# Tanh-gated attention block with routed dynamics, cross-attention and expert feed-forward

A Trainium2 kernel in raw Bass, and a series of changes to it. Each change is traced through the code, then its result is given.

The kernel runs 8 sequences of 256 tokens through a first cross-attention, a routed two-step controller, a second cross-attention and a mixture of eight experts, with every semaphore written by hand. In the attention stage PE forms scores by query, DVE reduces them to maxima, and PE transposes those maxima into PSUM so that ACT can copy them into the extra rows `qs[96:102]`. PE then forms scores by key, ACT takes their exponentials into `probs`, `weigh_values` sums the values into the two `o` banks, and DVE normalises them into `attnT` for `project` and `residual`. Pool refills the two `v_aug` slots as `pv_done` frees them. Each engine works through its own program in order, and counts on `max_done`, `maxT_ready`, `exp_done`, `pv_done`, `attn_ready` and `x1_ready` order the engines against one another.

## The inputs

The reference program's inputs, by name, type and shape:

~~~text
x: float32 [8, 256, 128]
ctx_1024: float32 [8, 256, 128]
g_xattn: float32 [2]
g_ffn: float32 [2]
L0_xattn_Wq: float32 [128, 128]
L0_xattn_bq: float32 [128]
L0_xattn_Wk: float32 [128, 128]
L0_xattn_bk: float32 [128]
L0_xattn_Wv: float32 [128, 128]
L0_xattn_bv: float32 [128]
L0_xattn_Wo: float32 [128, 128]
L0_xattn_bo: float32 [128]
L0_ffn_integration_weight: float32 [128]
L0_ffn_mu: float32 [128]
L0_ffn_router_w1: float32 [128, 32]
L0_ffn_router_b1: float32 [32]
L0_ffn_router_w2: float32 [32, 8]
L0_ffn_router_b2: float32 [8]
L0_ffn_halt_w1: float32 [128, 32]
L0_ffn_halt_b1: float32 [32]
L0_ffn_halt_w2: float32 [32, 1]
L0_ffn_halt_b2: float32 [1]
L0_ffn_expert_w1: float32 [8, 256, 64]
L0_ffn_expert_b1: float32 [8, 64]
L0_ffn_expert_w2: float32 [8, 64, 384]
L0_ffn_expert_b2: float32 [8, 384]
L0_ffn_shared_w1: float32 [256, 64]
L0_ffn_shared_b1: float32 [64]
L0_ffn_shared_w2: float32 [64, 384]
L0_ffn_shared_b2: float32 [384]
L0_ffn_shared_weight: float32 []
L0_ffn_refine_w1: float32 [128, 256]
L0_ffn_refine_b1: float32 [256]
L0_ffn_refine_w2: float32 [256, 128]
L0_ffn_refine_b2: float32 [128]
L1_ffn_Wr: float32 [128, 8]
L1_ffn_br: float32 [8]
L1_ffn_W1: float32 [8, 128, 512]
L1_ffn_b1: float32 [8, 512]
L1_ffn_W2: float32 [8, 128, 512]
L1_ffn_b2: float32 [8, 512]
L1_ffn_W3: float32 [8, 512, 128]
L1_ffn_b3: float32 [8, 128]
~~~

## The kernel

This version passes the check below. Parts that the changes do not touch are left out, as marked.

~~~python
from contextlib import ExitStack
import concourse.bass as bass
from concourse import mybir
F32 = mybir.dt.float32
F32R = mybir.dt.float32r
BF16 = mybir.dt.bfloat16
U32 = mybir.dt.uint32
U16 = mybir.dt.uint16
F8 = mybir.dt.float8e4
ALU = mybir.AluOpType
ACT = mybir.ActivationFunctionType
AX = mybir.AxisListType
B, S, D = 8, 256, 128
T = B * S
P = 128
NT = T // P
CH = 512
NC = T // CH
TC = CH // P
BC = CH // S
H, HD = 16, 8
PAIRS = H // 2
GROUPS = H // 4
ROWS = 6 * HD
EPS = 1e-5
E = 8
HID = 64
DT = 0.1
FF = 512
MT = FF // P
ONE_BF16 = 0x3F80
CAP = 40.0
class Chain:
    def __init__(self, engine, semaphore):
        self.engine, self.semaphore, self.n = engine, semaphore, 0
    def then(self, instruction):
        instruction.then_inc(self.semaphore, 1)
        self.n += 1
    def wait(self):
        self.engine.wait_ge(self.semaphore, self.n)
def flamingo(nc, a, out):
    ctx = ExitStack()
    with ctx:
        def sb(name, shape, dt=F32):
            return ctx.enter_context(nc.sbuf_tensor(name, shape, dt))
        def sem(name):
            return ctx.enter_context(nc.semaphore(name))
# ... lines 48 to 85 left out
        def sa(name, shape, dt=F32):
            return stage_a.enter_context(nc.sbuf_tensor(name, shape, dt))
# ... lines 88 to 90 left out
        wvT = sa("wvT", [P, D])
        wo = sa("wo", [P, GROUPS, D])
        qk_bias = sa("qk_bias", [P, 2])
        bv = sa("bv", [P, D])
        bo = sa("bo", [P, D])
        qk = sa("qk", [P, 2, CH])
        rest = sa("rest", [P, 2, CH])
        parts = sa("parts", [P, 2, 3, CH], BF16)
        qs = sa("qs", [P, PAIRS, T], BF16)
        ks = sa("ks", [P, PAIRS, 2, T], BF16)
        v_all = xT[:].rearrange("p (t h d) -> p t h d", h=H, d=HD)
        v_aug = sa("v_aug", [P, BC, 2, H, 32])
        probs = sa("probs", [P, 2, 4, 2, S])
        negmax = sa("negmax", [P, PAIRS, 2, 2])
        max_rest = sa("max_rest", [P, PAIRS, 2, 2])
        max_parts = sa("max_parts", [P, 2, PAIRS, 2, 3], BF16)
        sumsT = sa("sumsT", [P, CH // 32, 32])
        recip = sa("recip", [P, CH // 32])
        recips = sa("recips", [P, 2, S])
        attnT = sa("attnT", [P, BC, GROUPS, S])
        stage_a.close()
        stage_b = ExitStack()
        def sm(name, shape, dt=F32):
            return stage_b.enter_context(nc.sbuf_tensor(name, shape, dt))
        hidden = sm("hidden", [P, 2, 4, NC, CH])
        hidden_end = nc.sbuf_base
        chosen = sm("chosen", [P, 2, 4, NC, CH], F8)
        shared_h = sm("shared_h", [96, NC, CH])
        soft = sm("soft", [P, 3, 2, CH])
        v = sm("v", [P, NC, CH])
        weight = sm("weight", [P, 2, NC, CH])
        sig_g = sm("sig_g", [P, 3, CH])
        sig_a = sm("sig_a", [P, 3, CH])
        halt = sm("halt", [P, CH])
        unmasked = sm("unmasked", [P, 2, CH])
        routeT = sm("routeT", [P, NC, CH], BF16)
        w1t = sm("w1t", [P, 3, CH])
        w2t = sm("w2t", [P, 2, CH])
        hf = hidden[:].rearrange("p k j c n -> p (k j c n)")
# ... lines 130 to 142 left out
        def sc(name, shape, dt=F32):
            return stage_c.enter_context(nc.sbuf_tensor(name, shape, dt))
# ... lines 145 to 174 left out
        stacked = nc.dram_tensor("stacked", [2, D, 6, T], BF16).ap()
        bank = [ctx.enter_context(nc.psum_tensor(f"bank{i}", [P, CH], F32)) for i in range(8)]
        s1 = [(0, 1), (2, 3)]
        s2 = [bank[4], bank[5]]
        o = [bank[6], bank[7]]
# ... lines 180 to 194 left out
        parts_ready = sem("parts_ready")
        stacked_out = [sem(f"stacked_out{c}") for c in range(NC)]
        stacks_in = [sem(f"stacks_in{c}") for c in range(NC)]
        ks_zero = sem("ks_zero")
# ... lines 199 to 201 left out
        max_parts_ready = sem("max_parts_ready")
        maxT_psum = sem("maxT_psum")
        maxT_ready = sem("maxT_ready")
        s2_ready = sem("s2_ready")
        exp_done = sem("exp_done")
        pv_done = sem("pv_done")
        attn_ready = sem("attn_ready")
        y_psum = sem("y_psum")
        x1_ready = sem("x1_ready")
        dve_step = sem("dve_step")
        pool_step = sem("pool_step")
# ... lines 213 to 273 left out
        N_CONSTS = 9
        N_WEIGHTS = 23
        block = ctx.enter_context(nc.Block())
        def chunk(c):
            return slice(c * CH, (c + 1) * CH)
        def gate_use(it, c):
            return (4 + 3 * it) * c + 4 * NC * it
        @block.sync
        def _(sp):
            xv = a["x"].rearrange("(t p) f -> p t f", p=P)
            sp.dma_start(x[:, 0:TC, :], xv[:, 0:TC, :]).then_inc(x_in[0], 16)
            for dst, src in ((ident, a["ident"]), (wqT, a["wqT"]), (wkT, a["wkT"]), (wvT, a["wvT"])):
                sp.dma_start(dst[:], src).then_inc(consts_in, 16)
            sp.dma_start(ctxT[:], a["ctxT"]).then_inc(ctx_in, 16)
            for c in range(1, NC):
                sp.dma_start(x[:, c * TC:(c + 1) * TC, :], xv[:, c * TC:(c + 1) * TC, :]).then_inc(x_in[c], 16)
            for dst, src in ((rw1, "rw1"), (rw2, "rw2"), (rb1, "rb1"), (ew1, "ew1"), (eb1, "eb1"), (ew2, "ew2"), (eb2, "eb2"),
                             (choice_rows, "choice_rows"), (sw1, "sw1"), (sb1, "sb1"), (sw2, "sw2"), (sb2, "sb2"), (hw2, "hw2"),
                             (mu, "mu"), (iota24, "iota24"), (fw1, "fw1"), (fb1, "fb1"), (fw2, "fw2")):
                sp.dma_start(dst[:], a[src]).then_inc(weights_in, 16)
            for dst, src in ((rb2, "rb2"), (hb2, "hb2"), (iw, "iw"), (fb2, "fb2")):
                sp.dma_start(dst[:], a[src].partition_broadcast(P)).then_inc(weights_in, 16)
            sp.dma_start(shared_w[:, 0:1], a["shared_w"].partition_broadcast(P)).then_inc(weights_in, 16)
            for c in range(NC):
                sp.wait_ge(parts_ready, c + 1)
                pc = parts
                for s, r0, r1, lo in ((0, 0, 3, 0), (0, 3, 4, 2), (0, 4, 6, 1)):
                    sp.dma_start(stacked[s, :, r0:r1, chunk(c)], pc[:, s, lo:lo + r1 - r0, :]).then_inc(stacked_out[c], 16)
                for r0, r1, part in ((0, 3, 2), (3, 5, 1), (5, 6, 0)):
                    sp.dma_start(stacked[1, :, r0:r1, chunk(c)],
                                 pc[:, 1, part:part + 1, :].to_broadcast([P, r1 - r0, CH])).then_inc(stacked_out[c], 16)
                sp.wait_ge(stacked_out[c], 96)
                sp.wait_ge(ks_zero, c + 1)
                for h in range(2):
                    rows = slice(ROWS * h, ROWS * h + ROWS)
                    view = stacked.rearrange("s (p a d) r n -> s a (d r) p n", a=2, d=HD)
                    sp.dma_start(qs[rows, :, chunk(c)], view[0, h, :, :, chunk(c)]).then_inc(stacks_in[c], 16)
                    sp.dma_start(ks[rows, :, h, chunk(c)], view[1, h, :, :, chunk(c)]).then_inc(stacks_in[c], 16)
                    sp.dma_start(ks[96:102, :, h, chunk(c)].bitcast(U16), a["max_rows"][h].rearrange("r (p n) -> r p n", p=PAIRS)).then_inc(stacks_in[c], 16)
            sp.wait_ge(x1_ready, B)
            sp.dma_start(choice_sel.bitcast(U16), a["choice_sel"]).then_inc(selectors_in, 16)
            sp.dma_start(weight_sel, a["weight_sel"]).then_inc(selectors_in, 16)
# ... lines 316 to 318 left out
            for c in range(NC):
                sp.dma_start(ctxm[:, c * TC:(c + 1) * TC, :], cv[:, c * TC:(c + 1) * TC, :]).then_inc(ctx2_in, 16)
            for dst, src in ((wr, a["wr"]), (br, a["br"].partition_broadcast(P)), (b12, a["b12"]), (b3, a["b3"]), (iota8, a["iota8"])):
                sp.dma_start(dst[:], src).then_inc(small2_in, 16)
            for e in range(E):
                if e >= 2:
# ... lines 325 to 335 left out
        def _(pool):
# ... lines 337 to 341 left out
            def rstd_of(norm):
                for c in range(NC):
                    pool.wait_ge(stats_ready, NC * norm + c + 1)
                    r = rstd[:, c * TC:(c + 1) * TC]
                    steps.then(nc.gpsimd.tensor_scalar(r, meanvar[:, c * TC:(c + 1) * TC, 1], EPS, None, ALU.add))
                    steps.wait()
                    nc.gpsimd.tensor_tensor(r, r, minus_half[:, 0:TC], ALU.pow).then_inc(rstd_ready, 1)
# ... lines 349 to 354 left out
            for b in range(B):
                if b % BC == 0:
                    pool.wait_ge(v_ready, b // BC + 1)
                if b >= BC:
                    pool.wait_ge(pv_done, GROUPS * (b - BC + 1))
                nc.gpsimd.tensor_copy(v_aug[:, b % BC, :, :, 0:HD], v_all[:, 2 * b:2 * b + 2, :, :]).then_inc(v_aug_ready, 1)
            pool.wait_ge(weights_in, 16 * N_WEIGHTS)
            for i in range(3):
# ... lines 363 to 380 left out
            nc.gpsimd.tensor_tensor(fb2[:], fb2[:], iw[:], ALU.mult).then_inc(fb2_ready, 1)
            pool.wait_ge(x1_ready, B)
            nc.gpsimd.memset(route, 0.0).then_inc(route_zero, 1)
            rstd_of(1)
# ... lines 385 to 399 left out
            def split_weights(e):
                pool.wait_ge(w_in[e], 48)
                if e >= 2:
                    pool.wait_ge(up_psum, NC * MT * (e - 1))
                steps.then(nc.gpsimd.tensor_copy(w12_hi[:, e % 2, :, :], w12[:, e % 2, :, :]))
                steps.wait()
                nc.gpsimd.tensor_tensor(w12_lo[:, e % 2, :, :], w12[:, e % 2, :, :], w12_hi[:, e % 2, :, :].bitcast(F32),
                                        ALU.subtract).then_inc(w12_ready, 1)
# ... lines 408 to 417 left out
        def _(act):
            for dst, src in ((qk_bias, a["qk_bias"]), (gates, a["gates"]), (bv, a["bv"].partition_broadcast(P)),
                             (bo, a["bo"].partition_broadcast(P)), (wo, a["wo"])):
                act.dma_start(dst[:], src).then_inc(consts_in, 16)
            act.wait_ge(consts_in, 16 * N_CONSTS)
            nc.scalar.activation(tg[:], gates[:], ACT.Tanh).then_inc(tg_ready, 1)
            for c in range(NC):
                act.wait_ge(xT_psum, c + 1)
                nc.scalar.copy(xT[:, chunk(c)], bank[4 * (c % 2)][:]).then_inc(xT_ready, 1)
                act.wait_ge(qkv_psum, c + 1)
                if c >= 1:
                    act.wait_ge(parts_ready, c)
                    act.wait_ge(stacked_out[c - 1], 96)
                for s in range(2):
                    ps = bank[4 * (c % 2) + 1 + s]
                    nc.scalar.activation(qk[:, s, :], ps[:], ACT.Identity, bias=qk_bias[:, s:s + 1]).then_inc(qk_high, 1)
                    nc.scalar.activation(parts[:, s, 2, :], ps[:], ACT.Identity, bias=qk_bias[:, s:s + 1]).then_inc(qk_high, 1)
            for b in range(B):
                for half in range(2):
                    act.wait_ge(maxT_psum, 2 * b + half + 1)
                    src = o[half][:].bitcast(BF16)[96:102, :].rearrange("r (p n) -> r p n", n=S)
                    nc.scalar.copy(qs[96:102, 4 * half:4 * half + 4, b * S:(b + 1) * S], src).then_inc(maxT_ready, 1)
                for h in range(H):
                    g = GROUPS * b + h // 4
                    act.wait_ge(s2_ready, H * b + h + 1)
                    if h % 4 == 0 and g >= 2:
                        act.wait_ge(pv_done, g - 1)
                    nc.scalar.activation(probs[:, g % 2, h % 4, :, :], s2[h % 2][:].rearrange("p (k q) -> p k q", k=2), ACT.Exp,
                                         scale=float(HD) ** -0.5).then_inc(exp_done, 1)
            act.wait_ge(weights_in, 16 * N_WEIGHTS)
            for c in range(NC):
                act.wait_ge(xT_psum, NC + c + 1)
                nc.scalar.copy(xT[:, chunk(c)], bank[c][:]).then_inc(xT_ready, 1)
                act.wait_ge(router_psum, c + 1)
                nc.scalar.activation(router_h[:, c, :], bank[4 + c % 2][0:32, :], ACT.Gelu, bias=rb1[:, 0:1]).then_inc(router_h_ready, 1)
            nc.scalar.activation(shared_w[:, 1:2], shared_w[:, 0:1], ACT.Exp, scale=-1.0)
            act.wait_ge(gap_ready, 1)
            nc.scalar.activation(w_first, gap, ACT.Exp).then_inc(exp_gap_ready, 1)
            for c in range(NC):
                act.wait_ge(routeT32_ready, c + 1)
                nc.scalar.copy(routeT[:, c, :], routeT32[:, c, :]).then_inc(routeT_ready, 1)
            for n in range(0, 8 * NC, 2):
                k, j, c = n % 8 // 4, n % 4, n // 8
                act.wait_ge(chosen_psum, n + 1)
                nc.scalar.activation(chosen[:, k, j, c, :], bank[4 + n % 4][:], ACT.Copy, saturate=False).then_inc(chosen_ready, 1)
            for n in range(2 * NC):
                act.wait_ge(weight_psum, n + 1)
                nc.scalar.copy(weight[:, n % 2, n // 2, :], bank[n % 4][:]).then_inc(weight_ready, 1)
            steps = Chain(act, act_step)
            def gelus(it, c):
                n = NC * it + c
                for j in range(4):
                    e = 4 * n + j
                    act.wait_ge(hidden_psum, 5 * n + j + 1)
                    if e >= 2:
                        act.wait_ge(masked_first, e - 1)
                        act.wait_ge(masked_second, e - 1)
                    nc.scalar.activation(unmasked[:, e % 2, :], bank[(5 * n + j) % 2][:], ACT.Gelu, bias=eb1[:, j:j + 1]).then_inc(gelu_done, 1)
                act.wait_ge(hidden_psum, 5 * n + 5)
                nc.scalar.activation(shared_h[:, c, :], bank[(5 * n + 4) % 2][0:96, :], ACT.Gelu, bias=sb1[:, 0:1]).then_inc(gelu_done, 1)
            def softplus(it, c):
                for k in range(3):
                    u = 3 * (NC * it + c) + k
                    act.wait_ge(capped_ready, u + 1)
                    t = soft[:, k, c % 2, :]
                    steps.then(nc.scalar.activation(t, t, ACT.Exp))
                    steps.wait()
                    nc.scalar.activation(t, t, ACT.Ln, bias=1.0).then_inc(ln_done, 1)
            def sigmoids(it, c):
                n = NC * it + c
                if n:
                    act.wait_ge(state_ready, n)
                outs = [(halt, hb2[:, 0:1])] + [(sig_g[:, k, :], sb2[:, 2:3] if k == 0 else 0.0) for k in range(3)]
                if it:
                    outs += [(sig_a[:, k, :], sb2[:, 0:1] if k == 0 else 0.0) for k in range(3)]
                for i, (dst, bias) in enumerate(outs):
                    w = gate_use(it, c) + i
                    act.wait_ge(gate_psum, w + 1)
                    nc.scalar.activation(dst[:] if i == 0 else dst, bank[5 + w % 3][:], ACT.Sigmoid, bias=bias).then_inc(sigmoid_done, 1)
            for it in range(2):
                for c in range(NC):
# ... lines 499 to 505 left out
            for c in range(NC):
                for m in range(2):
                    act.wait_ge(refine_psum, 2 * c + m + 1)
                    if c >= 1 and m == 0:
                        act.wait_ge(refined_psum, c)
                    nc.scalar.activation(w2t[:, m, :], bank[m][:], ACT.Gelu, bias=fb1[:, m:m + 1]).then_inc(refine_h_ready, 1)
            for c in range(NC):
                act.wait_ge(xT_psum, 2 * NC + c + 1)
                nc.scalar.copy(xT[:, chunk(c)], bank[4 + c][:]).then_inc(xT_ready, 1)
            for b in range(B + 1):
                if b < B:
# ... lines 517 to 523 left out
                if b > 0:
                    act.wait_ge(probsT_psum, b)
                    if b >= 3:
                        act.wait_ge(fused_psum, b - 2)
                    nc.scalar.copy(probsT[:, (b - 1) % 2, :, :].rearrange("p k q -> p (k q)"), bank[2 + (b - 1) % 2][:]).then_inc(probsT_ready, 1)
            for c in range(NC):
                act.wait_ge(xT_psum, 3 * NC + c + 1)
                nc.scalar.copy(xT[:, chunk(c)], bank[c][:]).then_inc(xT_ready, 1)
            for c in range(NC):
                nc.scalar.copy(xT_hi[:, chunk(c)], bank[c][:]).then_inc(xT_hi_ready, 1)
            act.wait_ge(gap2_ready, 1)
            nc.scalar.activation(w_top[:, 1, :], gap2[:], ACT.Exp).then_inc(w2nd_ready, 1)
            for c in range(NC):
                act.wait_ge(shareT_psum, c + 1)
                nc.scalar.copy(shareT[:, c, :], bank[4 + c % 2][0:E, :]).then_inc(shareT_ready, 1)
            for n in range(E * NC * MT):
                e, m = n // (NC * MT), n % MT
# ... lines 541 to 545 left out
        def _(dve):
            steps = Chain(dve, dve_step)
            def layer_norm_stats(c):
                for t in range(c * TC, (c + 1) * TC):
                    steps.then(nc.vector.bn_stats(stats[:, t, :], x[:, t, :]))
                steps.wait()
                for t in range(c * TC, (c + 1) * TC):
                    last = nc.vector.bn_aggr(meanvar[:, t, :], stats[:, t, :])
                last.then_inc(stats_ready, 1)
            def layer_norm_apply(c, n):
                dve.wait_ge(rstd_ready, n)
                for t in range(c * TC, (c + 1) * TC):
                    last = nc.vector.tensor_scalar(xn[:, t, :], x[:, t, :], meanvar[:, t, 0:1], rstd[:, t:t + 1],
                                                   ALU.subtract, ALU.mult)
                last.then_inc(xn_ready, 1)
            for c in range(NC):
                dve.wait_ge(x_in[c], 16)
                layer_norm_stats(c)
            dve.wait_ge(consts_in, 16 * N_CONSTS)
            steps.then(nc.vector.tensor_copy(identb[:], ident[:]))
            dve.wait_ge(tg_ready, 1)
            nc.vector.tensor_scalar(bo[:], bo[:], tg[:, 0:1], None, ALU.mult).then_inc(bo_gated, 1)
            for c in range(NC):
                layer_norm_apply(c, c + 1)
            for c in range(NC):
                dve.wait_ge(qkv_psum, c + 1)
# ... lines 572 to 574 left out
                for s in range(2):
                    pc = parts[:, s]
                    dve.wait_ge(qk_high, 4 * c + 2 * s + 2)
                    steps.then(nc.vector.tensor_tensor(rest[:, s, :], qk[:, s, :], pc[:, 2, :], ALU.subtract))
# ... lines 579 to 585 left out
            def maxima(b, p):
                n = PAIRS * b + p
                dve.wait_ge(s1_ready, n + 1)
                i, j = s1[n % 2]
                for h, bk in enumerate((i, j)):
                    last = nc.vector.tensor_reduce(negmax[:, p, h, :], bank[bk][:].rearrange("p (q k) -> p q k", q=2), AX.X, ALU.max, negate=True)
                last.then_inc(max_done, 1)
            def split_maxima(b):
                dve.wait_ge(max_done, PAIRS * (b + 1))
                if b:
                    dve.wait_ge(maxT_psum, 2 * b)
                hi, mid, lo = (max_parts[:, :, :, :, i].rearrange("p q r h -> p r h q") for i in range(3))
                steps.then(nc.vector.tensor_copy(hi, negmax[:]))
                steps.wait()
                steps.then(nc.vector.tensor_tensor(max_rest[:], negmax[:], hi, ALU.subtract))
                steps.wait()
                steps.then(nc.vector.tensor_copy(mid, max_rest[:]))
                steps.wait()
                nc.vector.tensor_tensor(lo, max_rest[:], mid, ALU.subtract).then_inc(max_parts_ready, 1)
            def normalise(b, half):
                n = 2 * b + half
                dve.wait_ge(pv_done, GROUPS * b + 2 * half + 2)
                if b >= 2 and half == 0:
                    dve.wait_ge(y_psum, b - 1)
                if n:
                    dve.wait_ge(attn_ready, n)
                steps.then(nc.vector.transpose(sumsT[:].rearrange("p i r -> p (i r)"), o[half][:]))
                steps.wait()
                steps.then(nc.vector.reciprocal(recip[:], sumsT[:, :, HD]))
                steps.wait()
                steps.then(nc.vector.transpose(recips[:].rearrange("p a q -> p (a q)"), recip[:].rearrange("p (i o) -> p i o", o=1).to_broadcast([P, CH // 32, 32])))
                steps.wait()
                nc.vector.tensor_tensor(attnT[:, b % BC, 2 * half:2 * half + 2, :], o[half][:].rearrange("p (a q) -> p a q", a=2),
                                        recips[:], ALU.mult).then_inc(attn_ready, 1)
            def residual(b):
                dve.wait_ge(y_psum, b + 1)
                if b % BC == 0:
                    dve.wait_ge(xb_ready, b // BC + 1)
                xb = x[:, 2 * b:2 * b + 2, :].rearrange("p t f -> p (t f)")
                nc.vector.scalar_tensor_tensor(xb, s2[0][:, 0:2 * D], tg[:, 0:1], xb, ALU.mult, ALU.add).then_inc(x1_ready, 1)
            for p in range(PAIRS):
                maxima(0, p)
            split_maxima(0)
            for b in range(B):
                for p in range(PAIRS):
                    if p == 2 and b > 0:
                        residual(b - 1)
                    if b + 1 < B:
                        maxima(b + 1, p)
                    if p == 6:
                        normalise(b, 0)
                if b + 1 < B:
                    split_maxima(b + 1)
                normalise(b, 1)
            residual(B - 1)
            for c in range(NC):
                dve.wait_ge(x1_ready, BC * (c + 1))
                layer_norm_stats(c)
            for c in range(NC):
                layer_norm_apply(c, NC + c + 1)
            dve.wait_ge(logits_psum, 1)
            dve.wait_ge(weights_in, 16 * N_WEIGHTS)
            steps.then(nc.vector.tensor_tensor(logits, bank[6][:, 0:NT * E].rearrange("p (t e) -> p t e", e=E),
                                               rb2[:].rearrange("p (o e) -> p o e", o=1).to_broadcast([P, NT, E]), ALU.add))
            steps.wait()
            for t in range(NT):
                steps.then(nc.vector.max(top[:, t, :], logits[:, t, :]))
            steps.wait()
            for t in range(NT):
                steps.then(nc.vector.max_index(top_at[:, t, :], top[:, t, :], logits[:, t, :]))
            nc.vector.tensor_tensor(gap, top[:, :, 1], top[:, :, 0], ALU.subtract).then_inc(gap_ready, 1)
            steps.wait()
            steps.then(nc.vector.tensor_copy(top_atf, top_at[:, :, 0:2]))
            steps.wait()
            dve.wait_ge(route_zero, 1)
            for k in range(2):
                nc.vector.tensor_tensor(route[:, :, 32 * k:32 * k + 24], iota24[:].rearrange("p (o e) -> p o e", o=1).to_broadcast([P, NT, 24]),
                                        top_atf[:, :, k:k + 1].to_broadcast([P, NT, 24]), ALU.is_equal)
# ... lines 664 to 684 left out
            def mask_first(it, c):
                for j in range(4):
                    e = 4 * (NC * it + c) + j
                    dve.wait_ge(gelu_done, 5 * (NC * it + c) + j + 1)
                    nc.vector.tensor_tensor(hidden[:, 0, j, c, :], unmasked[:, e % 2, :], chosen[:, 0, j, c, :], ALU.mult).then_inc(masked_first, 1)
            def softplus(it, c):
                def capped(k):
                    u = 3 * (NC * it + c) + k
                    dve.wait_ge(soft_psum, u + 1)
                    nc.vector.tensor_scalar(soft[:, k, c % 2, :], bank[2 + u % 3][:], sb2[:, 1:2] if k == 0 else 0.0, CAP,
                                            ALU.add, ALU.min).then_inc(capped_ready, 1)
                def uncapped(k):
                    u = 3 * (NC * it + c) + k
                    dve.wait_ge(ln_done, u + 1)
                    t = soft[:, k, c % 2, :]
                    nc.vector.scalar_tensor_tensor(t, bank[2 + u % 3][:], sb2[:, 1:2] if k == 0 else 0.0, t, ALU.add, ALU.max).then_inc(soft_done, 1)
# ... lines 701 to 706 left out
            def scale_first(c):
                s = [soft[:, k, c % 2, :] for k in range(3)]
                dve.wait_ge(soft_done, 3 * c + 3)
                steps.then(nc.vector.tensor_scalar(s[0], s[0], shared_w[:, 2:3], None, ALU.mult))
                steps.then(nc.vector.tensor_tensor(s[1], s[1], weight[:, 0, c, :], ALU.mult))
                steps.then(nc.vector.tensor_tensor(s[2], s[2], weight[:, 1, c, :], ALU.mult))
# ... lines 713 to 736 left out
            def scale_second(c):
                dve.wait_ge(soft_done, 3 * (NC + c) + 3)
                for k in range(3):
                    sk = soft[:, k, c % 2, :]
                    steps.then(nc.vector.scalar_tensor_tensor(sk, xT[:, chunk(c)], mu[:, 0:1], sk, ALU.subtract, ALU.mult))
# ... lines 742 to 782 left out
            for c in range(NC):
                dve.wait_ge(x2_ready, c + 1)
                layer_norm_stats(c)
            for c in range(NC):
                layer_norm_apply(c, 2 * NC + c + 1)
            def fuse(b):
                dve.wait_ge(exp2_done, b + 1)
                steps.then(nc.vector.reciprocal(sums2[:, b, :], sums2[:, b, :]))
                steps.wait()
                steps.then(nc.vector.tensor_scalar(sums2[:, b, :], sums2[:, b, :], tg[:, 1:2], None, ALU.mult))
                steps.wait()
                dve.wait_ge(fused_psum, b + 1)
                for q in range(2):
                    xt = x[:, 2 * b + q, :]
                    last = nc.vector.scalar_tensor_tensor(xt, bank[4 + b % 2][:, q * D:(q + 1) * D], sums2[:, b, q:q + 1], xt, ALU.mult, ALU.add)
                last.then_inc(x3_ready, 1)
# ... lines 799 to 805 left out
            for c in range(NC):
                dve.wait_ge(x3_ready, BC * (c + 1))
                layer_norm_stats(c)
            for c in range(NC):
                layer_norm_apply(c, 3 * NC + c + 1)
            dve.wait_ge(small2_in, 16 * 5)
            dve.wait_ge(logits2_psum, 1)
# ... lines 813 to 847 left out
            def add_expert(k):
                e, c = k // NC, k % NC
                dve.wait_ge(down_psum, k + 1)
                if k >= NC:
                    dve.wait_ge(added, k - NC + 1)
                for t in range(TC):
                    xt = x[:, c * TC + t, :]
                    last = nc.vector.scalar_tensor_tensor(xt, bank[4 + k % 2][:, t * D:(t + 1) * D], share[:, c * TC + t, e:e + 1], xt,
                                                          ALU.mult, ALU.add)
                last.then_inc(added, 1)
            for n in range(E * NC * MT):
                e, k, m = n // (NC * MT), n // MT, n % MT
                dve.wait_ge(silu_done, n + 1)
                if k >= 2 and m == 0:
                    dve.wait_ge(down_psum, k - 1)
                nc.vector.scalar_tensor_tensor(gated[:, k % 2, m, :], bank[2 * (n % 2) + 1][:], b12[:, 1, e, m:m + 1], silu_g[:, n % 2, :],
                                               ALU.add, ALU.mult).then_inc(gated_ready, 1)
                if m == 1 and k > 0:
                    add_expert(k - 1)
            add_expert(E * NC - 1)
        @block.tensor
        def _(pe):
# ... lines 870 to 882 left out
                for t in range(TC):
                    n = (c * TC + t) * P
                    nc.tensor.matmul(bk[3][:, t * D:(t + 1) * D], ctxT[:, n:n + P], wvT[:], start=True, stop=True)
                pe.wait_ge(xT_ready, c + 1)
                nc.tensor.matmul(bk[1][:], wqT[:], xT[:, chunk(c)], start=True, stop=True).then_inc(qkv_psum, 1)
            def scores_by_query(b, p):
                n = PAIRS * b + p
                if n >= 2:
                    pe.wait_ge(max_done, n - 1)
                for h in range(2):
                    for q in range(2):
                        last = nc.tensor.matmul(bank[s1[n % 2][h]][:, q * S:(q + 1) * S],
                                                qs[0:96, p, b * S + q * P:b * S + (q + 1) * P],
                                                ks[0:96, p, h, b * S:(b + 1) * S], start=True, stop=True)
                last.then_inc(s1_ready, 1)
            def transpose_maxima(b, half):
                if half == 0:
                    pe.wait_ge(max_parts_ready, b + 1)
                if b:
                    pe.wait_ge(attn_ready, 2 * (b - 1) + half + 1)
                dst = o[half][:].bitcast(BF16)
                for i in range(4):
                    for q in range(2):
                        last = nc.tensor.transpose(dst[96:102, i * S + q * P:i * S + (q + 1) * P],
                                                   max_parts[:, q, 4 * half + i, :, :].rearrange("p h r -> p (h r)"), identb[:])
                last.then_inc(maxT_psum, 1)
            def scores_by_key(b, h):
                n = H * b + h
                if n >= 2:
                    pe.wait_ge(exp_done, n - 1)
                for k in range(2):
                    last = nc.tensor.matmul(s2[h % 2][:, k * S:(k + 1) * S],
                                            ks[0:102, h // 2, h % 2, b * S + k * P:b * S + (k + 1) * P],
                                            qs[0:102, h // 2, b * S:(b + 1) * S], start=True, stop=True)
                last.then_inc(s2_ready, 1)
            def weigh_values(b, g):
                pe.wait_ge(exp_done, H * b + 4 * g + 4)
                if g % 2 == 0:
                    pe.wait_ge(maxT_ready, 2 * b + g // 2 + 1)
                for k in range(2):
                    for j in range(4):
                        last = nc.tensor.matmul(o[g // 2][32 * j:32 * j + 32, (g % 2) * S:(g % 2 + 1) * S],
                                                v_aug[:, b % BC, k, 4 * g + j, :], probs[:, g % 2, j, k, :],
                                                start=(k == 0), stop=(k == 1), skip_group_check=True)
                last.then_inc(pv_done, 1)
            def project(b):
                pe.wait_ge(attn_ready, 2 * b + 2)
                for q in range(2):
                    for g in range(GROUPS):
                        last = nc.tensor.matmul(s2[0][:, q * D:(q + 1) * D], attnT[:, b % BC, g, q * P:(q + 1) * P], wo[:, g, :],
                                                start=(g == 0), stop=(g == GROUPS - 1))
                last.then_inc(y_psum, 1)
            pe.wait_ge(qk_high, 4 * NC)
            pe.wait_ge(v_ready, NC)
            pe.wait_ge(stacks_in[0], 96)
            for p in range(PAIRS):
                scores_by_query(0, p)
            for b in range(B):
                transpose_maxima(b, 0)
                transpose_maxima(b, 1)
                if (b + 1) % BC == 0 and b + 1 < B:
                    pe.wait_ge(stacks_in[(b + 1) // BC], 96)
                pe.wait_ge(maxT_ready, 2 * b + 2)
                pe.wait_ge(v_aug_ready, b + 1)
                for h in range(H):
                    if h == 4 and b > 0:
                        pe.wait_ge(exp_done, H * b + 3)
                        project(b - 1)
                        pe.wait_ge(x1_ready, b)
                    scores_by_key(b, h)
                    if h % 2 == 1 and b + 1 < B:
                        scores_by_query(b + 1, h // 2)
                    if h % 4 == 1 and h > 4:
                        weigh_values(b, h // 4 - 1)
                weigh_values(b, GROUPS - 1)
            project(B - 1)
            pe.wait_ge(weights_in, 16 * N_WEIGHTS)
            pe.wait_ge(x1_ready, B)
            pe.wait_ge(selectors_in, 32)
            def transpose_tiles(c, src, count, norm):
                pe.wait_ge(xn_ready, NC * norm + c + 1)
                for t in range(TC):
                    last = nc.tensor.transpose(bank[c][:, t * P:(t + 1) * P], src[:, c * TC + t, :], ident[:])
                last.then_inc(count, 1)
            for c in range(NC):
                transpose_tiles(c, xn, xT_psum, 1)
            for c in range(NC):
                pe.wait_ge(xT_ready, NC + c + 1)
                if c >= 2:
                    pe.wait_ge(router_h_ready, c - 1)
                nc.tensor.matmul(bank[4 + c % 2][0:32, :], rw1[:], xT[:, chunk(c)], start=True, stop=True).then_inc(router_psum, 1)
            for c in range(NC):
                pe.wait_ge(router_h_ready, c + 1)
# ... lines 976 to 984 left out
            for n in range(8 * NC):
                k, j, c = n % 8 // 4, n % 4, n // 8
                pe.wait_ge(routeT_ready, c + 1)
                if n >= 4 and n % 2 == 0:
                    pe.wait_ge(chosen_ready, n // 2 - 1)
                if n >= 4 and n % 2 == 1:
                    pe.wait_ge(routeT32_ready, NC + n // 2 - 1)
                nc.tensor.matmul(bank[4 + n % 4][:], choice_sel[:, k, j, :], routeT[:, c, :], start=True, stop=True).then_inc(chosen_psum, 1)
# ... lines 993 to 1002 left out
            def hidden_units(it, c):
# ... lines 1004 to 1006 left out
                for j in range(5):
# ... lines 1008 to 1010 left out
                    if j < 4:
                        w, dst = ew1[:, :, j * P:(j + 1) * P], bank[m % 2][:]
                    else:
                        w, dst = sw1, bank[m % 2][0:96, :]
                    last = nc.tensor.matmul(dst, w[:, 0, :], xT[:, chunk(c)], start=True, stop=not it)
                    if it:
                        last = nc.tensor.matmul(dst, w[:, 1, :], v[:, c, :], start=False, stop=True)
                    last.then_inc(hidden_psum, 1)
            def controller(dst, k, part, c):
                cols = slice(part * D, (part + 1) * D)
                if k == 0:
                    return nc.tensor.matmul(dst, sw2[:, cols], shared_h[:, c, :], start=True, stop=True)
                nc.tensor.matmul(dst, eb2_rows[:, k - 1, cols], routeT[:, c, :], start=True, stop=False)
                for j in range(4):
                    last = nc.tensor.matmul(dst, ew2[:, j, cols], hidden[:, k - 1, j, c, :], start=False, stop=(j == 3))
                return last
            def soft_parts(it, c):
                n = NC * it + c
                pe.wait_ge(gelu_done, 5 * n + 5)
                pe.wait_ge(masked_first, 4 * n + 4)
                pe.wait_ge(masked_second, 4 * n + 4)
                for k in range(3):
                    u = 3 * n + k
                    if u >= 3:
                        pe.wait_ge(soft_done, u - 2)
                    controller(bank[2 + u % 3][:], k, 1, c).then_inc(soft_psum, 1)
            def gate_parts(it, c):
                for i in range(7 if it else 4):
                    w = gate_use(it, c) + i
                    if w >= 3:
                        pe.wait_ge(sigmoid_done, w - 2)
                    dst = bank[5 + w % 3][:]
                    if i == 0:
                        last = nc.tensor.matmul(dst, hw2[:], shared_h[:, c, :], start=True, stop=True)
                    else:
                        last = controller(dst, (i - 1) % 3, 2 if i < 4 else 0, c)
                    last.then_inc(gate_psum, 1)
            for it in range(2):
# ... lines 1049 to 1072 left out
            def transpose_chunk(c, norm, first):
                pe.wait_ge(xn_ready, NC * norm + c + 1)
                for t in range(TC):
                    last = nc.tensor.transpose(bank[first + c][:, t * P:(t + 1) * P], xn[:, c * TC + t, :], ident[:])
                last.then_inc(xT_psum, 1)
# ... lines 1078 to 1138 left out
            def down(k):
                e, c = k // NC, k % NC
                pe.wait_ge(gated_ready, MT * (k + 1))
                if k >= 2:
                    pe.wait_ge(added, k - 1)
                for t in range(TC):
                    for m in range(MT):
                        last = nc.tensor.matmul(bank[4 + k % 2][:, t * D:(t + 1) * D], gated[:, k % 2, m, t * P:(t + 1) * P],
                                                w3[:, e % 2, m, :], start=(m == 0), stop=(m == MT - 1))
                last.then_inc(down_psum, 1)
            for n in range(E * NC * MT):
                e, k, m = n // (NC * MT), n // MT, n % MT
                if n % (NC * MT) == 0:
                    pe.wait_ge(w12_ready, e + 1)
                if n < NC * MT and m == 0:
                    pe.wait_ge(xT_hi_ready, NC)
                    pe.wait_ge(xT_lo_ready, k + 1)
# ... lines 1156 to 1167 left out
def lay_out(i, np):
# ... lines 1169 to 1194 left out
    return {
# ... lines 1196 to 1201 left out
        "shared_w": f["shared_weight"].reshape(1), "iota24": np.broadcast_to(np.tile(np.arange(E, dtype=np.float32), 3), (P, 24)),
# ... lines 1203 to 1215 left out
_OUTS = [((8, 256, 128), 'float32')]
def kernel(**inputs):
# ... lines 1218 to 1227 left out
    for name, v in arrays.items():
        v = c(v)
        feed[f"in_{name}_dram"] = v
        a[name] = nc.dram_tensor(f"in_{name}_dram", v.shape, _mybir.dt.from_np(v.dtype), kind="ExternalInput").ap()
    out = nc.dram_tensor("out_0_dram", (T, D), F32, kind="ExternalOutput").ap()
# ... lines 1233 to 1236 left out
~~~

## The check

Each version is built for the chip and then run in the instruction-level simulator with its race detector on. The run must end, and the outputs must be finite and agree with the reference within bounds. A version can fail by a data race (a PSUM bank conflict among them), a semaphore race, a deadlock, NaN or inf, wrong values, a read of memory that it has not written, or a refusal by the build. The simulator fills memory that was never written with NaN and refuses most reads of bytes that still belong to an earlier tile.

## Change 1, to the kernel above

~~~diff
--- before.py
+++ after.py
@@ -917,8 +917,8 @@
                 last.then_inc(s2_ready, 1)
             def weigh_values(b, g):
                 pe.wait_ge(exp_done, H * b + 4 * g + 4)
-                if g % 2 == 0:
-                    pe.wait_ge(maxT_ready, 2 * b + g // 2 + 1)
+                if g % 2 == 0 and b:
+                    pe.wait_ge(attn_ready, 2 * (b - 1) + g // 2 + 1)
                 for k in range(2):
                     for j in range(4):
                         last = nc.tensor.matmul(o[g // 2][32 * j:32 * j + 32, (g % 2) * S:(g % 2 + 1) * S],
~~~

In `weigh_values`, the wait on `maxT_ready` at even `g` becomes, for `b > 0`, a wait on `attn_ready` for the previous batch's half. Two things are to be checked: whether ACT's copy of the maxima out of `o[g // 2]` is complete before `weigh_values` writes that bank, and whether `attn_ready` at `2 * (b - 1) + g // 2 + 1` means that `normalise(b - 1, g // 2)` has finished.

After both transposes of batch `b`, PE runs `pe.wait_ge(maxT_ready, 2 * b + 2)`, and the head loop comes behind it. ACT adds one to `maxT_ready` per copied half, two per batch. A copy for batch `b + 1` first needs that batch's transposes through `maxT_psum`, and PE issues those later. So 2b + 2 counts both copies of batch `b`. `weigh_values(b, 0)` is issued at `h == 5`, after that wait, so ACT has read both `o` banks before PE writes them.

`normalise(b, half)` raises `attn_ready` on its closing multiply, which reads `o[half]`. The transpose that reads the same bank is finished by `steps.wait()`. With `n = 2 * b + half` it also awaits `attn_ready` at `n`, so `normalise(b - 1, g // 2)` is increment 2(b - 1) + g // 2 + 1. The new wait names exactly that: 2b - 1 at `g == 0` and 2b at `g == 2`. `transpose_maxima(b, half)` awaited both numbers before the head loop, so PE finds them met and cannot stall.

Verdict: it passes the check.

Result: the version passed the check.

## Change 2, to the kernel above

~~~diff
--- before.py
+++ after.py
@@ -940,13 +940,16 @@
             for b in range(B):
                 transpose_maxima(b, 0)
                 transpose_maxima(b, 1)
+                if b:
+                    weigh_values(b - 1, GROUPS - 1)
                 if (b + 1) % BC == 0 and b + 1 < B:
                     pe.wait_ge(stacks_in[(b + 1) // BC], 96)
-                pe.wait_ge(maxT_ready, 2 * b + 2)
                 pe.wait_ge(v_aug_ready, b + 1)
                 for h in range(H):
-                    if h == 4 and b > 0:
-                        pe.wait_ge(exp_done, H * b + 3)
+                    if h in (0, 3, H // 2):
+                        pe.wait_ge(maxT_ready, 2 * b + 1 + (h > 0))
+                    if h == 6 and b > 0:
+                        pe.wait_ge(exp_done, H * b + 5)
                         project(b - 1)
                         pe.wait_ge(x1_ready, b)
                     scores_by_key(b, h)
~~~

The PE loop gains a call `weigh_values(b - 1, GROUPS - 1)` after the maxima transposes, spreads the `maxT_ready` wait over three heads, and moves `project(b - 1)` to `h == 6`. Two things are to be checked: whether the maxima in `o[1]` stay intact until ACT has copied them, and whether `pv_done` rises once per group, as its waiters count.

The transposes put batch `b`'s maxima into partitions 96:102 of `o[1]`, across all 512 float32 columns. The added call has `g` equal to 3. It writes columns 256 to 511 of `o[1]` in four strips of 32 partitions, and its `maxT_ready` wait is skipped by `if g % 2 == 0`. The strip `j == 3` overwrites maxima, and no line holds it behind ACT's copy.

The line `weigh_values(b, GROUPS - 1)` at the end of the batch is still there, so group 3 of batch 0 is issued twice. The first issue brings `pv_done` to 4. Pool at its `b` of 2 awaits `GROUPS * (b - BC + 1)`, which is 4, and then copies new values into `v_aug[:, 0]`.

PE's second `weigh_values(0, 3)`, in batch 1, reads `v_aug[:, 0]`. PE has awaited `v_aug_ready` only to 1, and Pool's new copy is increment 3. Nothing orders that write against this read: a data race on `v_aug`. It is met before the fault in `o[1]`, because the call's first matmul already reads `v_aug` while writing only partitions 0 to 31.

Verdict: it fails with a data race.

Result: the version failed with a data race.

~~~text
RaceCondition: Single-core race (core 0)
READ(v_aug) without proper synchronization with prior op WRITE(v_aug) which is Pool instruction #26, but this READ is only synchronized with Pool instructions through #24.
Prior Instruction I-241 :  PL TensorCopy wait:S[pv_done]>=4 out=[dt.float32@v_aug_set:[[2048, 128], [32, 32], [1, 8]]] in=[dt.float32@xT_set+512:[[2048, 128], [1, 256]]]  update:S[v_aug_ready]++1
Current Instruction I-3880 :  PE Matmult wait:S[exp_done]>=16 out=[dt.float32@bank7_set+256:[[512, 32], [1, 256]]] in=[dt.float32@probs_set+2048:[[4096, 128], [1, 256]], dt.float32@v_aug_set+384:[[2048, 128], [1, 32]]] start_tensor_calc=True stop_tensor_calc=False tile_size=(128, 32) tile_position=(0, 0) 
~~~

## Change 3, on top of change 1

This one passes the check and is taken as given; later changes start from it.

~~~diff
--- before.py
+++ after.py
@@ -433,11 +433,11 @@
                     nc.scalar.activation(qk[:, s, :], ps[:], ACT.Identity, bias=qk_bias[:, s:s + 1]).then_inc(qk_high, 1)
                     nc.scalar.activation(parts[:, s, 2, :], ps[:], ACT.Identity, bias=qk_bias[:, s:s + 1]).then_inc(qk_high, 1)
             for b in range(B):
-                for half in range(2):
-                    act.wait_ge(maxT_psum, 2 * b + half + 1)
-                    src = o[half][:].bitcast(BF16)[96:102, :].rearrange("r (p n) -> r p n", n=S)
-                    nc.scalar.copy(qs[96:102, 4 * half:4 * half + 4, b * S:(b + 1) * S], src).then_inc(maxT_ready, 1)
                 for h in range(H):
+                    if h < 2:
+                        act.wait_ge(maxT_psum, 2 * b + h + 1)
+                        src = bank[s1[h][0]][:].bitcast(BF16)[96:102, :].rearrange("r (p n) -> r p n", n=S)
+                        nc.scalar.copy(qs[96:102, 4 * h:4 * h + 4, b * S:(b + 1) * S], src).then_inc(maxT_ready, 1)
                     g = GROUPS * b + h // 4
                     act.wait_ge(s2_ready, H * b + h + 1)
                     if h % 4 == 0 and g >= 2:
@@ -628,14 +628,13 @@
             split_maxima(0)
             for b in range(B):
                 for p in range(PAIRS):
-                    if p == 2 and b > 0:
+                    if p == 3 and b > 0:
                         residual(b - 1)
                     if b + 1 < B:
                         maxima(b + 1, p)
-                    if p == 6:
-                        normalise(b, 0)
                 if b + 1 < B:
                     split_maxima(b + 1)
+                normalise(b, 0)
                 normalise(b, 1)
             residual(B - 1)
             for c in range(NC):
@@ -898,9 +897,7 @@
             def transpose_maxima(b, half):
                 if half == 0:
                     pe.wait_ge(max_parts_ready, b + 1)
-                if b:
-                    pe.wait_ge(attn_ready, 2 * (b - 1) + half + 1)
-                dst = o[half][:].bitcast(BF16)
+                dst = bank[s1[half][0]][:].bitcast(BF16)
                 for i in range(4):
                     for q in range(2):
                         last = nc.tensor.transpose(dst[96:102, i * S + q * P:i * S + (q + 1) * P],
@@ -940,13 +937,16 @@
             for b in range(B):
                 transpose_maxima(b, 0)
                 transpose_maxima(b, 1)
+                if b:
+                    weigh_values(b - 1, GROUPS - 1)
                 if (b + 1) % BC == 0 and b + 1 < B:
                     pe.wait_ge(stacks_in[(b + 1) // BC], 96)
-                pe.wait_ge(maxT_ready, 2 * b + 2)
                 pe.wait_ge(v_aug_ready, b + 1)
                 for h in range(H):
-                    if h == 4 and b > 0:
-                        pe.wait_ge(exp_done, H * b + 3)
+                    if h in (0, 3, H // 2):
+                        pe.wait_ge(maxT_ready, 2 * b + 1 + (h > 0))
+                    if h == 6 and b > 0:
+                        pe.wait_ge(exp_done, H * b + 5)
                         project(b - 1)
                         pe.wait_ge(x1_ready, b)
                     scores_by_key(b, h)
@@ -954,7 +954,7 @@
                         scores_by_query(b + 1, h // 2)
                     if h % 4 == 1 and h > 4:
                         weigh_values(b, h // 4 - 1)
-                weigh_values(b, GROUPS - 1)
+            weigh_values(B - 1, GROUPS - 1)
             project(B - 1)
             pe.wait_ge(weights_in, 16 * N_WEIGHTS)
             pe.wait_ge(x1_ready, B)
~~~

## Change 4, on top of change 3

~~~diff
--- before.py
+++ after.py
@@ -897,7 +897,9 @@
             def transpose_maxima(b, half):
                 if half == 0:
                     pe.wait_ge(max_parts_ready, b + 1)
-                dst = bank[s1[half][0]][:].bitcast(BF16)
+                if b:
+                    pe.wait_ge(attn_ready, 2 * (b - 1) + half + 1)
+                dst = o[half][:].bitcast(BF16)
                 for i in range(4):
                     for q in range(2):
                         last = nc.tensor.transpose(dst[96:102, i * S + q * P:i * S + (q + 1) * P],
~~~

`transpose_maxima` again writes the transposed maxima to `o[half]` and, for `b > 0`, first waits on `attn_ready` for the previous batch's half. Two things are to be checked: whether the bank that ACT copies into `qs[96:102]` is the one the transposes write, and whether that `attn_ready` count can be reached before `weigh_values(b - 1, GROUPS - 1)`, which PE issues afterwards.

In the version it starts from, ACT copies from `bank[s1[h][0]][:].bitcast(BF16)[96:102, :]`, which is bank 0 at `h == 0`, and this diff leaves that line alone. `transpose_maxima` now writes `o[half]`, banks 6 and 7, and still raises `maxT_psum`. In batch 0, `if b:` skips the new wait, so the count reaches 1 and ACT copies bank 0. That bank holds float32 scores from `scores_by_query(0, 6)`, the last even pair.

Read as bf16, six rows of 512 float32 words become 6144 values. Half of them, 3072, are the low 16 bits of a score, bare mantissa bits. A bf16 whose eight exponent bits are all ones is NaN or infinity, which is one bit pattern in 256, so about a dozen such values are to be expected in bank 0, and ACT copies them to `qs[96:102]`.

The second place also fails. `transpose_maxima(1, 1)` awaits `attn_ready` at 2, `normalise(0, 1)` awaits `pv_done` at 4, and the fourth increment is `weigh_values(0, 3)`, issued afterwards. That circle closes in batch 1; the copy of non-finite values happens in batch 0.

Verdict: it produces NaN or inf.

Result: the version produced NaN or inf.

~~~text
NonfiniteError: bank0 has 12 nan elements, 0.1953125%
~~~

## Change 5, on top of change 3

~~~diff
--- before.py
+++ after.py
@@ -937,16 +937,13 @@
             for b in range(B):
                 transpose_maxima(b, 0)
                 transpose_maxima(b, 1)
-                if b:
-                    weigh_values(b - 1, GROUPS - 1)
                 if (b + 1) % BC == 0 and b + 1 < B:
                     pe.wait_ge(stacks_in[(b + 1) // BC], 96)
+                pe.wait_ge(maxT_ready, 2 * b + 2)
                 pe.wait_ge(v_aug_ready, b + 1)
                 for h in range(H):
-                    if h in (0, 3, H // 2):
-                        pe.wait_ge(maxT_ready, 2 * b + 1 + (h > 0))
-                    if h == 6 and b > 0:
-                        pe.wait_ge(exp_done, H * b + 5)
+                    if h == 4 and b > 0:
+                        pe.wait_ge(exp_done, H * b + 3)
                         project(b - 1)
                         pe.wait_ge(x1_ready, b)
                     scores_by_key(b, h)
~~~

The PE loop drops its call `weigh_values(b - 1, GROUPS - 1)`, waits once for `maxT_ready` at `2 * b + 2`, and returns `project(b - 1)` to `h == 4`. Two things are to be checked: whether the last group of every batch is still issued, so that `pv_done` reaches each count `normalise` awaits, and whether `residual(b - 1)` at `p == 3` can run before PE passes its `x1_ready` wait.

The head loop issues groups 0 to 2 only, and the one remaining call for group 3 is `weigh_values(B - 1, GROUPS - 1)` behind the loop. Batch 0 therefore leaves `pv_done` at 3, short of the 4 that `normalise(0, 1)` awaits. `residual(0)` at `p == 3` follows `maxima(2, 2)`, whose scores come at `h == 5`, behind the `x1_ready` wait at `h == 4`. Both places fail, but neither is reached.

Batch 0 already stops. In the version it starts from, ACT copies half `h` inside its head loop, under `if h < 2`. At `h == 0` ACT copies half 0, `maxT_ready` becomes 1, and ACT then awaits `s2_ready` at 1. The copy of half 1 stands at `h == 1`, behind that wait.

PE now runs `pe.wait_ge(maxT_ready, 2 * b + 2)`, needing 2, before its head loop. `scores_by_key(0, 0)`, which raises `s2_ready` to 1, lies behind it. PE needs ACT's second copy, and ACT needs PE's first head. Neither moves, and DVE waits in `maxima(1, 0)` for scores PE never issues.

Verdict: it deadlocks.

Result: the version deadlocked.

~~~text
DeadlockException: Deadlock detected!
simulate(): machine quiescent with 28 timeline(s) still parked — deadlock:
  core 0 I-145: parked on SemWait { wait: SyncWait { sync_type: semaphore, id: 139, ant_name: Some("x1_ready"), wait_mode: sem_ge_imm, wait_value: Some(8), wait_reg: None }, receive_overhead_ns: 0 }
  core 0 I-1881: parked on SemWait { wait: SyncWait { sync_type: semaphore, id: 129, ant_name: Some("s1_ready"), wait_mode: sem_ge_imm, wait_value: Some(9), wait_reg: None }, receive_overhead_ns: 7 }
  core 0 I-1882: parked on DeviceAcquire { device: Engine { engine: DVE, component: WAIT_STAGE }, role: OTHER, parts: DeviceParts { mask: 65535, mode: 0 } }
  core 0 I-1884: parked on DeviceAcquire { device: Engine { engine: DVE, component: WAIT_STAGE }, role: OTHER, parts: DeviceParts { mask: 65535, mode: 0 } }
[cut]
~~~
